# A change to a kernel

A Trainium2 kernel in raw Bass. Each change is traced through the code before it is run; then its result is given, and at the end why.

## The inputs

From the reference program:

~~~python
kernel_name = 'mk_conv_preact_d1_conv_nchw384_r2_1af4f1'
_drawn_inputs = setup_inputs
def setup_inputs(seed: int=0):
    np.random.seed(seed)
    _w = jnp.asarray
    def _rec_inputs():
        import jax
        import jax.numpy as jnp
        _gk = jax.random.key(seed)
        x = -0.0003483 + 1 * jax.random.normal(jax.random.fold_in(_gk, 1), (16, 192, 48, 48), jnp.float32)
        return x
    x = _rec_inputs()
    def _L0_conv_setup():
        import jax, jax.numpy as jnp
        import numpy as np
        EPS = 1e-12
        key = jax.random.key(seed)
        k1, k2, k3 = jax.random.split(key, 3)
        b, c, H, W = (16, 192, 48, 48)
        heads = 8
        x = jax.random.normal(k1, (b, c, H, W), dtype=jnp.float32)
        w_qkv = jax.random.normal(k2, (c, 3 * c), dtype=jnp.float32) / np.sqrt(c)
        temperature = jnp.ones((1, heads, 1, 1), dtype=jnp.float32)
        w_out = jax.random.normal(k3, (c, c), dtype=jnp.float32) / np.sqrt(c)
        b_out = jnp.zeros((c,), dtype=jnp.float32)
        return {'x': x, 'w_qkv': w_qkv, 'temperature': temperature, 'w_out': w_out, 'b_out': b_out}
    _L0_conv_all = _L0_conv_setup()
    _L0_conv_in = {k: v for k, v in _L0_conv_all.items() if k in ('w_qkv', 'temperature', 'w_out', 'b_out')}
    del _L0_conv_all
    return {'x': x, 'L0_conv_w_qkv': _L0_conv_in['w_qkv'], 'L0_conv_temperature': _L0_conv_in['temperature'], 'L0_conv_w_out': _L0_conv_in['w_out'], 'L0_conv_b_out': _L0_conv_in['b_out']}
def setup_inputs(seed=0):
    import zlib
    import numpy as np
    out = dict(_drawn_inputs(seed))
    spreads = {'L0_conv_temperature': (1.0, 0.2), 'L0_conv_b_out': (0.0, 0.1)}
    factors = {}
    for name, (base, spread) in spreads.items():
        noise = np.random.default_rng([zlib.crc32(name.encode()), seed]).standard_normal(out[name].shape)
        drawn = base * np.exp(spread * noise) if base else spread * noise
        out[name] = jnp.asarray(drawn.astype(out[name].dtype))
    for name, factor in factors.items():
        out[name] = (out[name] * factor).astype(out[name].dtype)
    return out
~~~

## The kernel

This version passes the check below. Parts that the changes do not touch are left out, as marked.

~~~python
from contextlib import ExitStack
import numpy as np
import concourse.bass as bass
from concourse import mybir
ALU = mybir.AluOpType
ACT = mybir.ActivationFunctionType
F32 = mybir.dt.float32
F16 = mybir.dt.float16
BF16 = mybir.dt.bfloat16
AX_X = mybir.AxisListType.X
P = 128
HEADS = 8
CG = 6
GN_EPS = 1e-5
NORM_EPS = 1e-12
NX = 3
TOK_RING = 4
RING = 4
LOAD_LAG = 2
AHEAD = 3
XN_RING = 3
GN_COL = 400
X_SCALE = 1 / 8
M_SCALE = 8.0
W_SCALE = 16.0
A_SCALE = 16.0
NORM_FACTOR = W_SCALE * X_SCALE ** 2
LOGIT_FACTOR = NORM_FACTOR / (W_SCALE ** 2 * X_SCALE ** 2)
M_EVAC = M_SCALE / (W_SCALE ** 2 * A_SCALE)
G_C, G_HL, G_B = 192, 256, 448
PE_A = {1: ["spread"], 8: ["v"], 13: ["m"]}
PE_B = {0: ["gram"], 4: ["w0", "sums"], 6: ["w1"], 13: ["scores"], 15: ["norms"]}
ACT_A = {0: ["h6"], 3: ["x7", "x8", "spread", "h7"], 5: ["exp"], 8: ["h8"], 10: ["v"], 15: ["m"]}
ACT_B = ["t0", "t1", "t2", "p0", "p1", 0, "p2", 1, 2, 3, 4, 5, "x6"]
POOL_B = ["power", "p0", "p1", "p2", 0, 1, 2, 3, 4, "norms", 5, 6, 7, 8]
VEC_A = {1: ["diag"], 3: ["soft_in"], 4: ["soft_out"], 12: ["v"], 17: ["m"]}
VEC_B = {0: ["gram", "stats"], 4: ["z", "var"], 6: ["t0", "t1", "scale", "t2"], 11: ["norms"]}
FIRST_PE_A = {16: ["sums"]}
FIRST_PE_B = {0: ["gram"], 2: ["w0"], 7: ["w1", "scores"], 14: ["norms"]}
FIRST_ACT_A = {"start": ["z0", "z1", "z2", "z3", "z4", "z5"], 1: ["z6", "z7"], 2: ["z8"]}
FIRST_ACT_B = [0, "t0", "t1", "t2", "p0", "p1", 1, "p2", 2, 3, 4, 5, "x6"]
FIRST_POOL_B = ["power", 0, "p0", "p1", "p2", 1, "norms", 2, 3, 4, 5, 6, 7, 8]
FIRST_VEC_A = {"start": ["z0", "z1", "z2", "high", "z3", "z4", "low", "bn"], 1: ["z5"], 2: ["z6"], 3: ["z7"], 4:
               ["bn", "bn", "bn", "bn", "z8", "bn", "bn", "bn", "bn", "bn", "bn", "bn", "bn", "bn", "bn"], 13:
               ["stats"], 16: ["var"], 17: ["scale"]}
FIRST_VEC_B = {0: ["gram", "z", "t0", "t1"], 1: ["t2", "norms"]}
BN_A = {6: 1, 8: 3, 9: 1, 10: 1, 13: 2, 15: 2, 16: 1, 17: 4}
BN_B = {}
VECTOR_SLOTS = (1, 2, 3, 14, 16)
LAST_PE_A = {0: ["m"]}
LAST_PE_B = {2: ["gram"], 4: ["w0"], 6: ["w1"], 9: ["scores"], 10: ["norms"], 14: ["spread"], 15: ["v"]}
LAST_ACT_A = {0: ["m"]}
LAST_ACT_B = ["t0", "t1", "p0", "t2", "p1", "p2", "spread", "exp", "v"]
LAST_POOL_B = ["p0", "p1", "p2", "norms"]
LAST_VEC_A = {0: ["m"]}
LAST_VEC_B = {0: ["gram"], 4: ["z"], 6: ["t0", "t1"], 7: ["t2"], 8: ["norms"], 11: ["diag"], 14: ["soft_in",
              "soft_out"], 15: ["v"]}
SUMS_AT = next(n for n, what in PE_B.items() if "sums" in what)
def slot_is_vector(j):
    return j in VECTOR_SLOTS
def preact_attention(nc, x, w_qkv, temperature, w_out, b_out, ident, groups, headmask, out):
    B, C, H, W = x.shape
    N = H * W
    D = C // HEADS
    C1 = C - P
    PAIRS = B // 2
    SLOTS = N // P
    HC = C // 2
    NH = HEADS // 2
    GROUPS = 3
    GW = N // GROUPS
    BW = GW // 2
    TILE = 3 * N
    BN = [(c, min(512, N - c)) for c in range(0, N, 512)]
    NB = len(BN)
    OUTS = [(t, g * GW + k * BW) for g in range(GROUPS) for t in (0, 2, 1) for k in (0, 1)]
    NO = len(OUTS)
    NV = sum(slot_is_vector(j) for j in range(SLOTS))
    NA = SLOTS - NV
    CHUNKS = [(t, g) for g in range(GROUPS) for t in (0, 2, 1)]
    NC_ = len(CHUNKS)
    assert (SLOTS + NO) % RING == 0 and NO % RING == SLOTS % RING
    assert C == 192 and GW % P == 0 and SLOTS % 6 == 0 and PAIRS % 2 == 0
    x_d = x.rearrange("b c h w -> b c (h w)")
    o_d = out.rearrange("b c h w -> b c (h w)")
    with ExitStack() as ctx:
        def sb(name, shape, dt=F32):
            return ctx.enter_context(nc.sbuf_tensor(name, shape, dt))
        def sem(name):
            return ctx.enter_context(nc.semaphore(name))
        x_sb = sb("x_sb", [P, NX * TILE])
        h_sb = sb("h_sb", [P, 2, 3, N], F16)
        l_sb = sb("l_sb", [P, 2, 3, N], F16)
        hl = sb("hl", [P, 2, N], F16)
        xn = sb("xn", [P, XN_RING, GW])
        tok = sb("tok", [P, TOK_RING, 2, 384], F16)
        w0 = sb("w0", [P, 3 * C])
# ... lines 98 to 152 left out
        ml1 = sb("ml1", [P, 3, P], F16)
        st = h_sb[:, 1, :, :].rearrange("p t n -> p (t n)").bitcast(F32)
        st_grp = st[:, 0:6 * P]
        st_id = st[:, 768:896]
        st_wo = st[0:HC, 896:896 + 2 * C].rearrange("p (j c) -> p j c", j=2)
        g_ps = ctx.enter_context(nc.psum_tensor("g_ps", [P, 2, 512], F32))
        s_ps = ctx.enter_context(nc.psum_tensor("s_ps", [P, 2, 512], F32))
        u_ps = ctx.enter_context(nc.psum_tensor("u_ps", [P, RING, 512], F32))
        z_ps = s_ps[:, 1, 0:C].bitcast(F16)
        def slot_ps(j):
            return u_ps[:, j % RING, 0:384].bitcast(F16)
        def block_ps(n):
            return u_ps[:, (SLOTS + n) % RING, 0:BW]
        def sums_ps(first):
            return s_ps[:, 1, GN_COL:GN_COL + 18] if first else u_ps[:, (SLOTS + SUMS_AT + 3) % RING, GN_COL:GN_COL + 18]
        c_group = sem("c_group")
        c_in = sem("c_in")
        set_v = sem("set_v")
        fills = sem("fills")
        wv_tr = sem("wv_tr")
        x_in = [[sem(f"x_in{t}_{m}") for m in (0, 1)] for t in range(3)]
        stored = [sem(f"stored{t}") for t in range(3)]
        hl_in = [sem(f"hl_in{g}") for g in range(GROUPS)]
        bn_done = sem("bn_done")
        aggr = sem("aggr")
# ... lines 178 to 209 left out
        var_ok = sem("var_ok")
        grs_ok = sem("grs_ok")
        soft = sem("soft")
        exp_ok = sem("exp_ok")
        attn_s = sem("attn_s")
        attn = sem("attn")
        v_mm = sem("v_mm")
        vh_ok = sem("vh_ok")
        vl_ok = sem("vl_ok")
        m_mm = sem("m_mm")
        mh_ok = sem("mh_ok")
        ml_ok = sem("ml_ok")
        out_mm = sem("out_mm")
        out_ok = sem("out_ok")
        STAT, GVAR, NORM, SOFT, ATTN = 6, 4, 2, 5, 5
        def need(eng, s, value):
            if not isinstance(value, int) or value > 0:
                eng.wait_ge(s, value)
        class Chain:
            def __init__(self, eng, s, base, length):
                self.eng, self.s, self.base, self.length, self.n = eng, s, base, length, 0
            def then(self, ins):
                ins.then_inc(self.s, 1)
                self.n += 1
                assert self.n <= self.length
                if self.n < self.length:
                    self.eng.wait_ge(self.s, self.base + self.n)
        def xcol(q, t, c, n):
            return x_sb[:, bass.ds((q % NX) * TILE + t * N + c, n)]
        def for_pairs(eng, step):
            for p in range(-1, PAIRS):
                step(p)
        def hooks(p, first, usual, last, last_step):
            at_end = isinstance(p, int) and p == last_step
            return first if isinstance(p, int) and p < 0 else last if at_end else usual
        block = ctx.enter_context(nc.Block())
        @block.sync
        def _(sp):
            def fixed(v):
                return v if isinstance(v, int) else sp.snap(v)
            def places(q):
                return [[fixed((q % NX) * TILE + t * N + g * GW) for t in range(3)] for g in range(GROUPS)]
            def images(q):
                return [fixed(2 * q + b) for b in (0, 1)]
            def ends(at, image, dram, t, c, n):
                rows = [(slice(0, P), slice(0, P), t // 2)] if t != 1 else \
                    [(slice(C1 * b, C1 * b + C1), slice(P, C), b) for b in (0, 1)]
                return [(x_sb[part, bass.ds(at[t], n)],
                         dram[bass.ds(image[b], 1), chan, c:c + n].rearrange("o c n -> (o c) n")) for part, chan, b in rows]
            def load(at, image, par, t, g):
                for chip, dram in ends(at[g], image, x_d, t, g * GW, GW):
                    sp.dma_start(chip, dram).then_inc(x_in[t][par], 16)
            def copy_parts(par, g):
                cols = slice(g * GW, g * GW + GW)
                for b in (0, 1):
                    for i, part in enumerate((h_sb, l_sb)):
                        sp.dma_start(hl[C1 * i:C1 * i + C1, b, cols], part[C1 * b:C1 * b + C1, par, 1, cols]
                                     ).then_inc(hl_in[g], 16)
            def step(p, par, more):
                at, image, done = places(p), images(p), [fixed((p + 1) * NO + 2 * k + 2) for k in range(NC_)]
                image_in = images(p + NX)
                halves = [fixed((p + 1) * NC_ + 3 * g + 3) for g in range(GROUPS)]
                landed = [fixed((p * GROUPS + g + 1) * (32 if t == 1 else 16)) for t, g in CHUNKS]
                for k in range(NC_ + LOAD_LAG):
                    if k < NC_:
                        t, g = CHUNKS[k]
                        sp.wait_ge(out_ok, done[k])
                        for chip, dram in ends(at[g], image, o_d, t, g * GW, GW):
                            sp.dma_start(dram, chip).then_inc(stored[t], 16)
                        if t == 1 and not (isinstance(p, int) and p + 1 == PAIRS):
                            sp.wait_ge(l_ok, halves[g])
                            copy_parts(1 - par, g)
                    if more and k >= LOAD_LAG:
                        t, g = CHUNKS[k - LOAD_LAG]
                        sp.wait_ge(stored[t], landed[k - LOAD_LAG])
                        load(at, image_in, 1 - par, t, g)
            for q in range(NX):
                if q == 1:
                    sp.dma_start(w0[:, :], w_qkv[0:P, :]).then_inc(c_in, 16)
                    sp.dma_start(w1[0:C1, :], w_qkv[P:C, :]).then_inc(c_in, 16)
                    sp.dma_start(w1[C1:P, :], w_qkv[P:C, :]).then_inc(c_in, 16)
                    sp.dma_start(mask[:, :], headmask).then_inc(c_in, 16)
                    sp.dma_start(st_wo, w_out.rearrange("(j p) c -> p j c", j=2)).then_inc(c_in, 16)
                    with nc.allow_non_contiguous_dma(reason="biases and temperatures, once"):
                        sp.dma_start(bias[:, 0:1], b_out[0:P].rearrange("(p o) -> p o", o=1)).then_inc(c_in, 16)
                        sp.dma_start(bias[0:C1, 1:2], b_out[P:C].rearrange("(p o) -> p o", o=1)).then_inc(c_in, 16)
                        sp.dma_start(bias[C1:P, 1:2], b_out[P:C].rearrange("(p o) -> p o", o=1)).then_inc(c_in, 16)
                        t_d = temperature.rearrange("a (j g) b c -> (a b c g) j", j=2)
                        for g in range(NH):
                            sp.dma_start(tmp2[g * D:g * D + D, :], t_d[g:g + 1, :].to_broadcast([D, 2])).then_inc(c_in, 16)
                if q == 2:
                    sp.wait_ge(bn_done, 3)
                for t in (0, 2, 1):
                    for g in range(GROUPS):
                        load(places(q), images(q), q % 2, t, g)
            for g in range(GROUPS):
                sp.wait_ge(l_ok, 3 * g + 3)
                copy_parts(0, g)
            for p in range(PAIRS):
                step(p, p % 2, p + NX < PAIRS)
            for t in range(3):
                sp.wait_ge(stored[t], PAIRS * GROUPS * (32 if t == 1 else 16))
        @block.gpsimd
        def _(pool):
            def split(q, par, cs):
                for c in cs:
                    t, g = CHUNKS[c]
                    cols = slice(g * GW, g * GW + GW)
                    pool.wait_ge(h_ok, q * NC_ + c + 1)
                    if isinstance(q, int) and q == 0:
                        pool.wait_ge(xn0_ok, c + 1)
                    else:
                        pool.wait_ge(xn_ok, (q - 1) * NC_ + c + 1)
                    nc.gpsimd.tensor_tensor(l_sb[:, par, t, cols], xn[:, c % XN_RING, :], h_sb[:, par, t, cols],
                                            ALU.subtract).then_inc(l_ok, 1)
            def group_power(q):
                pool.wait_ge(var_ok, q + 1)
                nc.gpsimd.tensor_tensor(grs[:, :], gvar[:, :], minus_half[:, :].to_broadcast([P, 3]), ALU.pow
                                        ).then_inc(grs_ok, 1)
            def norm_power(q):
                pool.wait_ge(n8_ok, q + 1)
                nc.gpsimd.tensor_tensor(r8[:, :], n8[:, :], minus_half[0:HC, :].to_broadcast([HC, 8]), ALU.pow
                                        ).then_inc(r8_ok, 1)
            def low_product(q, k):
                pool.wait_ge(ph_ok, 3 * q + k + 1)
                nc.gpsimd.tensor_tensor(pl[:, k, :], pf[:, k, :], ph[:, k, :], ALU.subtract).then_inc(pl_ok, 1)
            def step(p, par=None, half=None):
                first = isinstance(p, int) and p < 0
                par = p % 2 if isinstance(p, int) else par
                if first:
                    group_power(0)
                    split(0, 0, range(NC_))
                more, norm_next = (not isinstance(p, int) or p + k < PAIRS for k in (1, 2))
                for what in hooks(p, FIRST_POOL_B, POOL_B, LAST_POOL_B, PAIRS - 2):
                    if isinstance(what, int):
                        if norm_next:
                            split(p + 2, par, [what])
                    elif what == "power":
                        if norm_next:
                            group_power(p + 2)
                    elif more:
                        norm_power(p + 1) if what == "norms" else low_product(p + 1, int(what[1]))
            pool.wait_ge(fills, 1)
            for_pairs(pool, step)
        @block.scalar
        def _(act):
            act.dma_start(st_grp, groups).then_inc(c_group, 16)
            act.dma_start(st_id, ident).then_inc(c_group, 16)
            def chunk_value(q, par, c):
                t, g = CHUNKS[c]
                if c == 0:
                    act.wait_ge(norm, (q + 1) * NORM)
                    if isinstance(q, int) and q == 1:
                        act.wait_ge(set_v, 5)
                need(act, l_ok, q * NC_ + c + 1 - XN_RING)
                nc.scalar.activation(xn[:, c % XN_RING, :], xcol(q, t, g * GW, GW), ACT.Identity,
                                     bias=rb[:, par, 1, t:t + 1], scale=rb[:, par, 0, t:t + 1]).then_inc(xn_ok, 1)
            def chunk_high(q, par, c):
                t, g = CHUNKS[c]
                nc.scalar.activation(h_sb[:, par, t, g * GW:g * GW + GW], xcol(q, t, g * GW, GW), ACT.Identity,
                                     bias=rb[:, par, 1, t:t + 1], scale=rb[:, par, 0, t:t + 1]).then_inc(h_ok, 1)
            def split(q, par, what):
                if isinstance(what, int) and CHUNKS[what][0] == 0 and what // 3 < GROUPS - 1:
                    need(act, out_mm, (q - 2) * NO + (what // 3 + 1) * NO // GROUPS)
                if not isinstance(what, str) or what[0] == "x":
                    chunk_value(q, par, int(str(what)[-1]))
                if not isinstance(what, str) or what[0] == "h":
                    chunk_high(q, par, int(str(what)[-1]))
            def to_tok(q, j):
                act.wait_ge(tr_mm, q * SLOTS + j + 1)
                need(act, gram_mm, q * SLOTS + j + 1 - TOK_RING)
                nc.scalar.copy(tok[:, j % TOK_RING, :, :].rearrange("p b n -> p (b n)"), slot_ps(j)
                               ).then_inc(tok_a, 1)
            def spread_norms(q):
                act.wait_ge(rq_mm, q + 1)
                nc.scalar.copy(rq[:, :, :].rearrange("p a c -> p (a c)"), s_ps[0:HC, 0, 0:4 * HC]).then_inc(rq_ok, 1)
            def exp(q):
                act.wait_ge(soft, (q + 1) * SOFT)
                nc.scalar.activation(ez[:, :, :], lz[:, :, :], ACT.Exp).then_inc(exp_ok, 1)
            def high_v(q):
                for b in (0, 1):
                    act.wait_ge(v_mm, 2 * q + b + 1)
                    nc.scalar.copy(vh[:, b, :], s_ps[0:HC, b, 0:2 * C]).then_inc(vh_ok, 1)
            def high_m(q):
                act.wait_ge(m_mm, 2 * q + 1)
                nc.scalar.mul(mh0[:, :, :].rearrange("p b c -> p (b c)"), s_ps[:, 0, 0:2 * C], M_EVAC).then_inc(mh_ok, 1)
                act.wait_ge(m_mm, 2 * q + 2)
                for b in (0, 1):
                    for i in (0, 1):
                        ins = nc.scalar.mul(mh1[C1 * i:C1 * i + C1, b, :], s_ps[C1 * b:C1 * b + C1, 1, 0:C], M_EVAC)
                ins.then_inc(mh_ok, 1)
            def small_gram(q):
                act.wait_ge(gram_mm, (q + 1) * SLOTS)
                for b in (0, 1):
                    nc.scalar.copy(e16[:, b, :], g_ps[:, b, G_C:512]).then_inc(e_ok, 1)
            def high_gram(q):
                for b in (0, 1):
                    act.wait_ge(gfull, 2 * q + b + 1)
                    nc.scalar.copy(q16[:, b, 0, :], g_ps[:, b, 0:256]).then_inc(gh_ok, 1)
            def high_t(q, k):
                src = g_ps[:, k, :] if k < 2 else s_ps[:, 0, :]
                act.wait_ge(t_mm, 3 * q + k + 1)
                nc.scalar.copy(tq[:, k, 0, :], src[:, 0:C]).then_inc(th_ok, 1)
            def high_p(q, k):
                act.wait_ge(pf_ok, 3 * q + k + 1)
                nc.scalar.copy(ph[:, k, :], pf[:, k, :]).then_inc(ph_ok, 1)
# ... lines 416 to 418 left out
            def of_chunk(what):
                return isinstance(what, int) or what[0] in "xh"
            def step(p, par=None, half=None):
                first = isinstance(p, int) and p < 0
                loop = not isinstance(p, int)
                par = p % 2 if not loop else par
                gram, small, norm_next = loop or p + 1 < PAIRS, not first, loop or p + 2 < PAIRS
                for j in (["start"] if first else []) + list(range(SLOTS)):
                    if j != "start" and gram and not slot_is_vector(j):
                        to_tok(p + 1, j)
                    for what in hooks(p, FIRST_ACT_A, ACT_A, LAST_ACT_A, PAIRS - 1).get(j, ()):
                        if first:
                            if str(what)[0] == "z":
                                if what == "z0":
                                    act.wait_ge(norm, NORM)
                                chunk_high(0, 0, int(what[1:]))
                            else:
                                split(1, 1, what)
                        elif of_chunk(what):
                            if gram:
                                split(p + 1, 1 - par, what)
                        elif small:
                            small_steps[what](p)
                if gram:
                    small_gram(p + 1)
                    high_gram(p + 1)
                for what in hooks(p, FIRST_ACT_B, ACT_B, LAST_ACT_B, PAIRS - 2):
                    if of_chunk(what):
                        if norm_next:
                            split(p + 2, par, what)
                    elif gram:
                        small_steps[what](p + 1)
            for_pairs(act, step)
        @block.vector
        def _(dve):
            V = nc.vector
            V.memset(minus_half[:, :], -0.5).then_inc(out_ok, NO)
            V.memset(ones[:, 0:1], 1.0)
            V.memset(ones[0:C1, 1:2], 1.0)
            V.memset(ones[C1:P, 1:2], 0.0)
            V.memset(ones[0:C1, 2:3], 0.0)
            V.memset(ones[C1:P, 2:3], 1.0)
            V.memset(wl1[C1:P, :], 0.0)
            for z in (wkh1, wkl1):
                V.memset(z[C1:P, 0, :], 0.0)
                V.memset(z[0:C1, 1, :], 0.0)
            V.memset(ml1[:, :, :], 0.0).then_inc(fills, 1)
            qk = slice(0, 2 * C)
            def group_constants():
                dve.wait_ge(c_group, 32)
                V.tensor_copy(grp[:, :, :].rearrange("p a m -> p (a m)"), st_grp)
                V.tensor_copy(id16[:, :], st_id)
                V.tensor_copy(id32[:, :], st_id[0:HC, 0:HC]).then_inc(set_v, 1)
            def high_constants():
                dve.wait_ge(c_in, 16 * (8 + NH))
                V.tensor_copy(mask16[:, :], mask[:, :])
                V.tensor_scalar(temp4[:, 0:2], tmp2[:, :], LOGIT_FACTOR, None, ALU.mult)
                V.tensor_scalar(temp4[:, 2:4], tmp2[:, :], LOGIT_FACTOR, None, ALU.mult)
                V.tensor_copy(bias[:, 2:3], bias[:, 0:1])
                V.tensor_scalar(wh0[:, :], w0[:, qk], W_SCALE, None, ALU.mult)
                V.tensor_scalar(wh1[:, :], w1[:, qk], W_SCALE, None, ALU.mult)
                for b in (0, 1):
                    V.tensor_scalar(wkh1[C1 * b:C1 * b + C1, b, :], w1[C1 * b:C1 * b + C1, C:2 * C], W_SCALE, None, ALU.mult)
                V.tensor_scalar(woh[:, :, 0:C], st_wo, W_SCALE, None, ALU.mult)
                V.tensor_scalar(woh[:, :, C:C + P], st_wo[:, :, 0:P], W_SCALE, None, ALU.mult).then_inc(set_v, 1)
            def low_constants():
                dve.wait_ge(set_v, 2)
                dve.wait_ge(fills, 1)
                def low(dst, src, hi):
                    return V.scalar_tensor_tensor(out=dst, in0=src, scalar=W_SCALE, in1=hi, op0=ALU.mult, op1=ALU.subtract)
                low(wl0[:, :], w0[:, qk], wh0[:, :])
                low(wl1[0:C1, :], w1[0:C1, qk], wh1[0:C1, :])
                for b in (0, 1):
                    r = slice(C1 * b, C1 * b + C1)
                    low(wkl1[r, b, :], w1[r, C:2 * C], wkh1[r, b, :])
                low(wol[:, :, 0:C], st_wo, woh[:, :, 0:C])
                low(wol[:, :, C:C + P], st_wo[:, :, 0:P], woh[:, :, C:C + P]).then_inc(set_v, 1)
                dve.wait_ge(wv_tr, 1)
                wv_ps = s_ps[0:HC, 0, 0:2 * C].rearrange("p (j c) -> p j c", j=2)
                V.tensor_scalar(wvh[:, :, :], wv_ps, W_SCALE, None, ALU.mult).then_inc(set_v, 1)
                dve.wait_ge(set_v, 4)
                low(wvl[:, :, :], wv_ps, wvh[:, :, :]).then_inc(set_v, 1)
            def piece(q, par, half, k):
                t, (c, w) = (0, 2, 1)[k // NB], BN[k % NB]
                if k % NB == 0:
                    dve.wait_ge(x_in[t][par], (half + 1) * GROUPS * (32 if t == 1 else 16))
                ins = V.bn_stats(bnst[:, t, 6 * (k % NB):6 * (k % NB) + 6], xcol(q, t, c, w))
                if k % NB == NB - 1:
                    ins.then_inc(bn_done, 1)
            def channel_stats(q):
                dve.wait_ge(bn_done, 3 * q + 3)
                V.memset(msq[:, :], 0.0)
                for t in range(3):
                    V.bn_aggr(mv[:, t, :], bnst[:, t, :]).then_inc(aggr, 1)
                dve.wait_ge(aggr, 3 * q + 3)
                ch = Chain(dve, stat, q * STAT, STAT)
                ch.then(V.tensor_tensor(msq[:, :], mv[:, :, 0], mv[:, :, 0], ALU.mult))
                ch.then(V.tensor_tensor(mv[:, :, 1], mv[:, :, 1], msq[:, :], ALU.add))
                ch.then(V.tensor_copy(parts[:, 0, :, :], mv[:, :, :]))
                ch.then(V.tensor_tensor(res1[:, :, :], mv[:, :, :], parts[:, 0, :, :], ALU.subtract))
                ch.then(V.tensor_copy(parts[:, 1, :, :], res1[:, :, :]))
                ch.then(V.tensor_tensor(parts[:, 2, :, :], res1[:, :, :], parts[:, 1, :, :], ALU.subtract))
            def chunk_value(c):
                t, g = CHUNKS[c]
                if c == 0:
                    dve.wait_ge(norm, NORM)
                need(dve, l_ok, c + 1 - XN_RING)
                V.tensor_scalar(xn[:, c % XN_RING, :], xcol(0, t, g * GW, GW), rb[:, 0, 0, t:t + 1], rb[:, 0, 1, t:t + 1],
                                ALU.mult, ALU.add).then_inc(xn0_ok, 1)
            def group_variance(q, first):
                dve.wait_ge(gn_mm, q + 1)
                ch = Chain(dve, gstep, q * GVAR, GVAR)
                ch.then(V.tensor_reduce(gsum[:, :, :],
                                        sums_ps(first).rearrange("p (t a s) -> p t s a", t=3, a=3),
                                        AX_X, ALU.add))
                ch.then(V.tensor_scalar(gsum[:, :, :], gsum[:, :, :], 1 / CG, None, ALU.mult))
                ch.then(V.tensor_tensor(gvar[:, :], gsum[:, :, 0], gsum[:, :, 0], ALU.mult))
                ch.then(V.tensor_tensor(gvar[:, :], gsum[:, :, 1], gvar[:, :], ALU.subtract))
                dve.wait_ge(gstep, (q + 1) * GVAR)
                V.tensor_scalar(gvar[:, :], gvar[:, :], GN_EPS, GN_EPS, ALU.add, ALU.max).then_inc(var_ok, 1)
            def scale_shift(q, par):
                dve.wait_ge(grs_ok, q + 1)
                need(dve, h_ok, (q - 1) * NC_)
                ch = Chain(dve, norm, q * NORM, NORM)
                ch.then(V.tensor_scalar(rb[:, par, 0, :], grs[:, :], X_SCALE, None, ALU.mult))
                ch.then(V.scalar_tensor_tensor(out=rb[:, par, 1, :], in0=gsum[:, :, 0], scalar=-1.0, in1=rb[:, par, 0, :],
                                               op0=ALU.mult, op1=ALU.mult))
            def to_tok(q, j):
                dve.wait_ge(tr_mm, q * SLOTS + j + 1)
                need(dve, gram_mm, q * SLOTS + j + 1 - TOK_RING)
                V.tensor_copy(tok[:, j % TOK_RING, :, :].rearrange("p b n -> p (b n)"), slot_ps(j)
                              ).then_inc(tok_v, 1)
            def norms(q):
                dve.wait_ge(nrm_mm, q + 1)
                V.tensor_scalar(n8[:, :], s_ps[0:HC, 0, 0:8], NORM_EPS ** 2 * NORM_FACTOR, None, ALU.max
                                ).then_inc(n8_ok, 1)
            def diagonals(q):
                dve.wait_ge(r8_ok, q + 1)
                V.tensor_tensor(dq[:, :, :], r8[:, 4:8].unsqueeze(2).to_broadcast([HC, 4, HC]),
                                id32[:, :].unsqueeze(1).to_broadcast([HC, 4, HC]), ALU.mult).then_inc(dq_ok, 1)
                V.tensor_tensor(rk[:, :], r8[:, 0:4], temp4[:, :], ALU.mult).then_inc(rk_ok, 1)
            def softmax_in(q):
                dve.wait_ge(rq_ok, q + 1)
                dve.wait_ge(s_mm, q + 1)
                dve.wait_ge(rk_ok, q + 1)
                ch = Chain(dve, soft, q * SOFT, SOFT)
                ch.then(V.tensor_tensor(lg[:, :, :].rearrange("p a c -> p (a c)"), s_ps[0:HC, 1, 0:4 * HC],
                                        rq[:, :, :].rearrange("p a c -> p (a c)"), ALU.mult))
                ch.then(V.tensor_reduce(lz[:, :, :], lg[:, :, :].rearrange("p a (g d) -> p a d g", g=NH), AX_X, ALU.add))
                ch.then(V.tensor_tensor(lz[:, :, :], lz[:, :, :], rk[:, :].unsqueeze(2).to_broadcast([HC, 4, D]), ALU.mult))
                ch.then(V.tensor_reduce(mx[:, :], lz[:, :, :], AX_X, ALU.max))
                ch.then(V.tensor_tensor(lz[:, :, :], lz[:, :, :], mx[:, :].unsqueeze(2).to_broadcast([HC, 4, D]),
                                        ALU.subtract))
# ... lines 572 to 589 left out
            def low_v(q):
                for b in (0, 1):
                    dve.wait_ge(vh_ok, 2 * q + b + 1)
                    V.tensor_tensor(vl[:, b, :], s_ps[0:HC, b, 0:2 * C], vh[:, b, :], ALU.subtract).then_inc(vl_ok, 1)
            def low_m(q):
                def lowm(dst, src, hi):
                    return V.scalar_tensor_tensor(out=dst, in0=src, scalar=M_EVAC, in1=hi, op0=ALU.mult, op1=ALU.subtract)
                dve.wait_ge(mh_ok, 2 * q + 1)
                lowm(ml0[:, :, :].rearrange("p b c -> p (b c)"), s_ps[:, 0, 0:2 * C],
                     mh0[:, :, :].rearrange("p b c -> p (b c)")).then_inc(ml_ok, 1)
                dve.wait_ge(mh_ok, 2 * q + 2)
                l1 = ml1[:, :, :].rearrange("p t c -> p (t c)")
                lowm(l1[0:C1, 0:C], s_ps[0:C1, 1, 0:C], mh1[0:C1, 0, :])
                lowm(l1[C1:P, C:2 * C], s_ps[C1:P, 1, 0:C], mh1[C1:P, 1, :]).then_inc(ml_ok, 1)
            def low_gram(q):
                for b in (0, 1):
                    dve.wait_ge(gh_ok, 2 * q + b + 1)
                    V.tensor_tensor(q16[:, b, 1, :], g_ps[:, b, 0:256], q16[:, b, 0, :], ALU.subtract
                                    ).then_inc(gl_ok, 1)
            def z_copy(q):
                dve.wait_ge(z_mm, q + 1)
                V.tensor_copy(z16[:, :, :].rearrange("p b c -> p (b c)"), z_ps).then_inc(z_ok, 1)
            def low_t(q, k):
                src = g_ps[:, k, :] if k < 2 else s_ps[:, 0, :]
                dve.wait_ge(th_ok, 3 * q + k + 1)
                w = (w0 if k < 2 else w1)[:, qk]
                V.tensor_tensor(pf[:, k, :], src[:, 0:2 * C], w, ALU.mult).then_inc(pf_ok, 1)
                V.tensor_tensor(tq[:, k, 1, :], src[:, 0:C], tq[:, k, 0, :], ALU.subtract).then_inc(tl_ok, 1)
            def result(q, n):
                (t, c), w = OUTS[n], BW
                dve.wait_ge(out_mm, q * NO + n + 1)
                xs = xcol(q, t, c, w)
                V.scalar_tensor_tensor(out=xs, in0=block_ps(n), scalar=bias[:, t:t + 1], in1=xs,
                                       op0=ALU.add, op1=ALU.add).then_inc(out_ok, 1)
            small_steps = {"gram": low_gram, "z": z_copy, "t0": lambda q: low_t(q, 0), "t1": lambda q: low_t(q, 1),
                           "t2": lambda q: low_t(q, 2), "norms": norms, "diag": diagonals, "soft_in": softmax_in,
                           "soft_out": softmax_out, "v": low_v, "m": low_m}
            def step(p, par=None, half=None):
                first = isinstance(p, int) and p < 0
                loop = not isinstance(p, int)
                if not loop:
                    par, half = p % 2, p // 2
                if first:
                    for k in range(3 * NB):
                        piece(0, 0, 0, k)
                        if k == NB - 1:
                            group_constants()
                    channel_stats(0)
                    group_variance(0, True)
                    scale_shift(0, 0)
                gram, small, norm_next = loop or p + 1 < PAIRS, not first, loop or p + 2 < PAIRS
                pieces = list(range(3 * NB)) if norm_next else []
                def partial(count):
                    for _ in range(count if pieces else 0):
                        piece(p + 2, par, half + 1, pieces.pop(0))
                def first_step(what):
                    if what[0] == "z":
                        chunk_value(int(what[1:]))
                    elif what == "bn":
                        partial(1)
                    else:
                        {"high": high_constants, "low": low_constants}[what]()
                for what in FIRST_VEC_A["start"] if first else ():
                    first_step(what)
                def norm_step(what):
                    if what == "scale":
                        scale_shift(p + 2, par)
                    elif what == "var":
                        group_variance(p + 2, first)
                    else:
                        channel_stats(p + 2)
                for j in range(SLOTS):
                    if gram and slot_is_vector(j):
                        to_tok(p + 1, j)
                    for what in hooks(p, FIRST_VEC_A, VEC_A, LAST_VEC_A, PAIRS - 1).get(j, ()):
                        if what in ("stats", "var", "scale"):
                            if norm_next:
                                norm_step(what)
                        elif first:
                            first_step(what)
                        elif small:
                            small_steps[what](p)
                    partial(0 if first else BN_A.get(j, 0))
                for n in range(NO):
                    if small:
                        result(p, n)
                    for what in hooks(p, FIRST_VEC_B, VEC_B, LAST_VEC_B, PAIRS - 2).get(n, ()):
                        if what in ("stats", "var", "scale"):
                            if norm_next:
                                norm_step(what)
                        elif gram:
                            small_steps[what](p + 1)
                    partial(0 if first else BN_B.get(n, 0))
                assert not pieces
            for_pairs(dve, step)
        @block.tensor
        def _(pe):
            def mm(dst, lhs, rhs, start, stop=False):
                return nc.tensor.matmul(dst, lhs, rhs, start=start, stop=stop, skip_group_check=True)
            def transpose_wv():
                pe.wait_ge(c_in, 16 * (8 + NH))
                for j in (0, 1):
                    cols = slice(2 * C + HC * j, 2 * C + HC * j + HC)
                    nc.tensor.transpose(s_ps[0:HC, 0, C * j:C * j + P], w0[:, cols], st_id)
                    last = nc.tensor.transpose(s_ps[0:HC, 0, C * j + P:C * j + C], w1[0:C1, cols], st_id[0:C1, 0:C1])
                last.then_inc(wv_tr, 1)
            def group_sums(q, first):
                pe.wait_ge(stat, (q + 1) * STAT)
                if not first:
                    pe.wait_ge(out_ok, (q - 1) * NO + SUMS_AT)
                dst_ps = sums_ps(first)
                for dst, srcs in ((0, ((0, 0), (1, 4))), (1, ((1, 1), (0, 2), (2, 3))), (2, ((2, 0), (1, 5)))):
                    for k, (src, g) in enumerate(srcs):
                        last = mm(dst_ps[:, 6 * dst:6 * dst + 6], grp[:, g, :],
                                  parts[:, :, src, :], k == 0, k == len(srcs) - 1)
                last.then_inc(gn_mm, 1)
            def in_tok(q, j):
                before = sum(slot_is_vector(k) for k in range(j))
                if slot_is_vector(j):
                    pe.wait_ge(tok_v, q * NV + before + 1)
                else:
                    pe.wait_ge(tok_a, q * NA + j - before + 1)
            def transposes(q, par, j):
                if j < RING:
                    need(pe, out_ok, (q - 1) * NO + NO - RING + j + 1)
                else:
                    in_tok(q, j - RING)
                if j * P % GW == 0:
                    pe.wait_ge(h_ok, q * NC_ + 3 * (j * P // GW) + 3)
                    pe.wait_ge(l_ok, q * NC_ + 3 * (j * P // GW) + 3)
                bank = slot_ps(j).rearrange("p (b n) -> p b n", b=2)
                px = slice(P * j, P * j + P)
                for b in (0, 1):
                    nc.tensor.transpose(bank[:, b, 0:P], h_sb[:, par, 2 * b, px], id16[:, :])
                    nc.tensor.transpose(bank[:, b, 256:384], l_sb[:, par, 2 * b, px], id16[:, :])
                nc.tensor.transpose(bank[:, :, P:P + C1], h_sb[:, par, 1, px], id16[:, :])
                nc.tensor.transpose(bank[:, :, P + C1:P + 2 * C1], l_sb[:, par, 1, px], id16[:, :]).then_inc(tr_mm, 1)
            def gram(q, j):
                in_tok(q, j)
# ... lines 729 to 739 left out
            def finish_gram(q):
                for b in (0, 1):
                    pe.wait_ge(e_ok, 2 * q + b + 1)
                    bank, e = g_ps[:, b, :], e16[:, b, :]
                    mm(bank[:, 0:P], e[:, 128:256], id16[:, :], False)
                    mm(bank[:, 0:P], id16[:, :], e[:, 128:256], False)
                    mm(bank[:, P:C], id16[:, :], e[:, 64:128], False)
                    mm(bank[:, P:C], id16[:, :], e[:, 256:320], False)
                    mm(bank[0:C1, G_C:G_C + C1], e[C1:P, 0:C1], id16[C1:P, C1:P], False)
                    mm(bank[0:C1, G_C:G_C + C1], id16[C1:P, C1:P], e[C1:P, 0:C1], False, True).then_inc(gfull, 1)
            def gram_weights(q, ready):
# ... lines 751 to 773 left out
                if ready:
                    last.then_inc(t_mm, 1)
                    return
                for b in (0, 1):
                    for i in (0, 1):
                        rows = slice(C1 * i, C1 * i + C1)
                        nc.tensor.transpose(z_ps[rows, C * b:C * b + P], q16[:, b, i, P:C], id16[:, :])
                        last = nc.tensor.transpose(z_ps[rows, C * b + P:C * b + C], q16[0:C1, b, i, C:256],
                                                   id16[0:C1, 0:C1])
                last.then_inc(z_mm, 1)
            def norms(q):
                pe.wait_ge(ph_ok, 3 * q + 3)
                pe.wait_ge(pl_ok, 3 * q + 3)
                pe.wait_ge(tl_ok, 3 * q + 3)
                for m in range(8):
                    b, j = m // 2 % 2, m % 2
                    cols = slice((C if m < 4 else 0) + HC * j, (C if m < 4 else 0) + HC * j + HC)
                    terms = [(ph[:, b, cols], 0), (pl[:, b, cols], 0), (ph[:, 2, cols], 1 + b), (pl[:, 2, cols], 1 + b)]
                    for k, (lhs, o) in enumerate(terms):
                        last = mm(s_ps[0:HC, 0, m:m + 1], lhs, ones[:, o:o + 1], k == 0, k == 3)
                last.then_inc(nrm_mm, 1)
            def scores(q):
                pe.wait_ge(tl_ok, 3 * q + 3)
                for b in (0, 1):
                    for j in (0, 1):
                        kc = slice(HC * j, HC * j + HC)
                        wk = slice(C + HC * j, C + HC * j + HC)
                        dst = s_ps[0:HC, 1, HC * (2 * b + j):HC * (2 * b + j) + HC]
                        terms = [(wh0[:, wk], tq[:, b, 0, kc]), (wh0[:, wk], tq[:, b, 1, kc]), (wl0[:, wk], tq[:, b, 0, kc]),
                                 (wkh1[:, b, kc], tq[:, 2, 0, kc]), (wkh1[:, b, kc], tq[:, 2, 1, kc]),
                                 (wkl1[:, b, kc], tq[:, 2, 0, kc])]
                        for k, (lhs, rhs) in enumerate(terms):
                            last = mm(dst, lhs, rhs, k == 0, k == 5)
                last.then_inc(s_mm, 1)
            def spread_norms(q):
                pe.wait_ge(dq_ok, q + 1)
                mm(s_ps[0:HC, 0, 0:4 * HC], mask[:, :], dq[:, :, :].rearrange("p a c -> p (a c)"), True, True
                   ).then_inc(rq_mm, 1)
            def attn_values(q):
                pe.wait_ge(attn, (q + 1) * ATTN)
                for b in (0, 1):
                    for j in (0, 1):
                        a_hi, a_lo = (ax[:, i, 2 * b + j, :, :].rearrange("p g d -> p (g d)") for i in (0, 1))
                        dst = s_ps[0:HC, b, C * j:C * j + C]
                        mm(dst, a_hi, wvh[:, j, :], True)
                        mm(dst, a_hi, wvl[:, j, :], False)
                        last = mm(dst, a_lo, wvh[:, j, :], False, True)
                    last.then_inc(v_mm, 1)
            def folded_weights(q):
                pe.wait_ge(vl_ok, 2 * q + 2)
                for b in (0, 1):
                    for j in (0, 1):
                        c0 = C * j
                        dst = s_ps[:, 0, C * b:C * b + C]
                        mm(dst, vh[:, b, c0:c0 + P], woh[:, j, 0:C], j == 0)
                        mm(dst, vh[:, b, c0:c0 + P], wol[:, j, 0:C], False)
                        last = mm(dst, vl[:, b, c0:c0 + P], woh[:, j, 0:C], False, j == 1)
                last.then_inc(m_mm, 1)
                for j in (0, 1):
                    for k in range(3):
                        for b in (0, 1):
                            v, wo = ((vh, woh), (vh, wol), (vl, woh))[k]
                            last = mm(s_ps[C1 * b:C1 * b + C1, 1, 0:C], v[:, b, C * j + P:C * j + C],
                                      wo[:, j, P * b:P * b + C], j == 0 and k == 0, j == 1 and k == 2)
                last.then_inc(m_mm, 1)
            def result(q, par, n, sums):
                (t, c), w = OUTS[n], BW
                if n == 0:
                    pe.wait_ge(ml_ok, 2 * q + 2)
                if n >= RING:
                    pe.wait_ge(out_ok, (q + 1) * NO + n - RING + 1)
                elif isinstance(q, int) and q == PAIRS - 1:
                    pe.wait_ge(out_ok, q * NO + NO - RING + (n + SLOTS) % RING + 1)
                if sums:
                    pe.wait_ge(gstep, (q + 2) * GVAR + 1)
                if n % (NO // GROUPS) == 0:
                    pe.wait_ge(hl_in[n // (NO // GROUPS)], (q + 1) * 64)
                dst = block_ps(n)
                h, l = (a[:, par, :, c:c + w] for a in (h_sb, l_sb))
                if t != 1:
                    b = t // 2
                    mm(dst, mh0[:, b, 0:P], h[:, t, :], True)
                    mm(dst, mh0[:, b, 0:P], l[:, t, :], False)
                    mm(dst, mh1[:, b, C1 * b:C1 * b + P], hl[:, b, c:c + w], False)
                    mm(dst, ml0[:, b, 0:P], h[:, t, :], False)
                    mm(dst, ml1[:, t, :], h[:, 1, :], False, True).then_inc(out_mm, 1)
                else:
                    mm(dst, ml1[:, 1, :], h[:, 1, :], True)
                    for b in (0, 1):
                        mm(dst[C1 * b:C1 * b + C1, :], mh1[:, b, P - P * b:C - P * b], hl[:, b, c:c + w], False)
                    for k, (m, a) in enumerate(((mh0, h), (mh0, l), (ml0, h))):
                        for b in (0, 1):
                            last = mm(dst[C1 * b:C1 * b + C1, :], m[:, b, P:C], a[:, 2 * b, :], False, k == 2)
                    last.then_inc(out_mm, 1)
            small_steps = {"gram": finish_gram, "w0": lambda q: gram_weights(q, False),
                           "w1": lambda q: gram_weights(q, True), "scores": scores, "norms": norms,
                           "spread": spread_norms, "v": attn_values, "m": folded_weights}
            def step(p, par=None, half=None):
                first = isinstance(p, int) and p < 0
                loop = not isinstance(p, int)
                par = p % 2 if not loop else par
                if first:
                    pe.wait_ge(set_v, 1)
                    group_sums(0, True)
                    transpose_wv()
                more, small, norm_next = loop or p + 1 < PAIRS, not first, loop or p + 2 < PAIRS
                if more:
                    for j in range(AHEAD):
                        transposes(p + 1, 1 - par, j)
                for j in range(SLOTS):
                    if more:
                        gram(p + 1, j)
                        if j + AHEAD < SLOTS:
                            transposes(p + 1, 1 - par, j + AHEAD)
                    for what in hooks(p, FIRST_PE_A, PE_A, LAST_PE_A, PAIRS - 1).get(j, ()):
                        if what == "sums":
                            if norm_next:
                                group_sums(p + 2, first)
                        elif small:
                            small_steps[what](p)
                if first:
                    pe.wait_ge(set_v, 5)
                    pe.wait_ge(fills, 1)
                for n in range(NO):
                    if small:
                        result(p, par, n, norm_next and n == SUMS_AT + 3)
                    for what in hooks(p, FIRST_PE_B, PE_B, LAST_PE_B, PAIRS - 2).get(n, ()):
                        if what == "sums":
                            if norm_next:
                                group_sums(p + 2, first)
                        elif more:
                            small_steps[what](p + 1)
            for_pairs(pe, step)
def constants():
    C, C1 = 192, 64
    channel = [np.arange(P), P + np.arange(P) % C1, np.arange(P)]
    image = [np.zeros(P, int), np.arange(P) // C1, np.ones(P, int)]
    grp = np.zeros((P, 6, P), np.float32)
    for n, (src, dst) in enumerate(((0, 0), (1, 1), (0, 1), (2, 1), (1, 0), (1, 2))):
        grp[:, n, :] = ((channel[src] // CG)[:, None] == (channel[dst] // CG)[None]) & \
            (image[src][:, None] == image[dst][None])
    head = np.arange(C // 2) // (C // HEADS)
    return {"ident": np.eye(P, dtype=np.float32), "groups": grp.reshape(P, 6 * P),
            "headmask": (head[:, None] == head[None]).astype(np.float32)}
_INS = ['x', 'L0_conv_w_qkv', 'L0_conv_temperature', 'L0_conv_w_out', 'L0_conv_b_out']
_OUTS = [((16, 192, 48, 48), 'float32')]
def kernel(**inputs):
# ... lines 921 to 928 left out
    for name, a in given.items():
        arrays[f"in_{name}_dram"] = a
        args.append(nc.dram_tensor(f"in_{name}_dram", a.shape, _mybir.dt.from_np(a.dtype), kind="ExternalInput").ap())
    for i, (shape, dtype) in enumerate(_OUTS):
        dt = _mybir.dt.from_np(_np.dtype(dtype))
        args.append(nc.dram_tensor(f"out_{i}_dram", shape, dt, kind="ExternalOutput").ap())
    preact_attention(nc, *args)
    r = _run(nc, [arrays], core_ids=[0])
    got = tuple(r.results[0][f"out_{i}_dram"] for i in range(len(_OUTS)))
    return got[0]
~~~

## The check

Each version is built for the chip and then run in the instruction-level simulator with its race detector on. The run must end, and the outputs must be finite and agree with the reference within bounds. A version can fail by a data race, a semaphore race, a deadlock, NaN or inf, wrong values, a read of memory that it has not written, or a refusal by the build. The simulator fills memory that was never written with NaN and refuses most reads of bytes that still belong to an earlier tile. The race detector takes semaphore waits and drains, with what follows from them, as order. Queue order serves between TensorE's matmuls and transposes, except in the row-tile case below; on another engine it does not order a compute instruction's write after an earlier compute instruction's read, whatever the distance. It also counts as data races, when nothing orders them, two engines on one PSUM bank and 32-partition quadrant, reads included; two matmuls from different row tiles of one tiling mode into one bank and quadrant; and two Pool instructions in which different Q7 cores both read or both write the same 16 partitions, the cores being counted from each operand's start partition. A wait on an engine's compute instruction covers its earlier compute instructions. Most reads of SBUF or PSUM bytes last written under another tensor's name are refused, padding included.

## Change 1, to the kernel above

~~~diff
--- before.py
+++ after.py
@@ -252,30 +252,29 @@
             def images(q):
                 return [fixed(2 * q + b) for b in (0, 1)]
             def ends(at, image, dram, t, c, n):
-                rows = [(slice(0, P), slice(0, P), t // 2)] if t != 1 else \
-                    [(slice(C1 * b, C1 * b + C1), slice(P, C), b) for b in (0, 1)]
-                return [(x_sb[part, bass.ds(at[t], n)],
-                         dram[bass.ds(image[b], 1), chan, c:c + n].rearrange("o c n -> (o c) n")) for part, chan, b in rows]
+                if t != 1:
+                    return x_sb[:, bass.ds(at[t], n)], dram[bass.ds(image[t // 2], 1), 0:P, c:c + n].rearrange("o c n -> (o c) n")
+                return (x_sb[:, bass.ds(at[1], n)],
+                        dram[bass.ds(image[0], 2), P:C, c:c + n])
             def load(at, image, par, t, g):
-                for chip, dram in ends(at[g], image, x_d, t, g * GW, GW):
-                    sp.dma_start(chip, dram).then_inc(x_in[t][par], 16)
+                chip, dram = ends(at[g], image, x_d, t, g * GW, GW)
+                sp.dma_start(chip, dram).then_inc(x_in[t][par], 16)
             def copy_parts(par, g):
                 cols = slice(g * GW, g * GW + GW)
-                for b in (0, 1):
-                    for i, part in enumerate((h_sb, l_sb)):
-                        sp.dma_start(hl[C1 * i:C1 * i + C1, b, cols], part[C1 * b:C1 * b + C1, par, 1, cols]
-                                     ).then_inc(hl_in[g], 16)
+                for i, part in enumerate((h_sb, l_sb)):
+                    sp.dma_start(hl[C1 * i:C1 * i + C1, :, cols].rearrange("c b n -> b c n"),
+                                 part[:, par, 1, cols].rearrange("(b c) n -> b c n", b=2)).then_inc(hl_in[g], 16)
             def step(p, par, more):
                 at, image, done = places(p), images(p), [fixed((p + 1) * NO + 2 * k + 2) for k in range(NC_)]
                 image_in = images(p + NX)
                 halves = [fixed((p + 1) * NC_ + 3 * g + 3) for g in range(GROUPS)]
-                landed = [fixed((p * GROUPS + g + 1) * (32 if t == 1 else 16)) for t, g in CHUNKS]
+                landed = [fixed((p * GROUPS + g + 1) * 16) for t, g in CHUNKS]
                 for k in range(NC_ + LOAD_LAG):
                     if k < NC_:
                         t, g = CHUNKS[k]
                         sp.wait_ge(out_ok, done[k])
-                        for chip, dram in ends(at[g], image, o_d, t, g * GW, GW):
-                            sp.dma_start(dram, chip).then_inc(stored[t], 16)
+                        chip, dram = ends(at[g], image, o_d, t, g * GW, GW)
+                        sp.dma_start(dram, chip).then_inc(stored[t], 16)
                         if t == 1 and not (isinstance(p, int) and p + 1 == PAIRS):
                             sp.wait_ge(l_ok, halves[g])
                             copy_parts(1 - par, g)
@@ -308,7 +307,7 @@
             for p in range(PAIRS):
                 step(p, p % 2, p + NX < PAIRS)
             for t in range(3):
-                sp.wait_ge(stored[t], PAIRS * GROUPS * (32 if t == 1 else 16))
+                sp.wait_ge(stored[t], PAIRS * GROUPS * 16)
         @block.gpsimd
         def _(pool):
             def split(q, par, cs):
@@ -501,7 +500,7 @@
             def piece(q, par, half, k):
                 t, (c, w) = (0, 2, 1)[k // NB], BN[k % NB]
                 if k % NB == 0:
-                    dve.wait_ge(x_in[t][par], (half + 1) * GROUPS * (32 if t == 1 else 16))
+                    dve.wait_ge(x_in[t][par], (half + 1) * GROUPS * 16)
                 ins = V.bn_stats(bnst[:, t, 6 * (k % NB):6 * (k % NB) + 6], xcol(q, t, c, w))
                 if k % NB == NB - 1:
                     ins.then_inc(bn_done, 1)
@@ -847,7 +846,7 @@
                 if sums:
                     pe.wait_ge(gstep, (q + 2) * GVAR + 1)
                 if n % (NO // GROUPS) == 0:
-                    pe.wait_ge(hl_in[n // (NO // GROUPS)], (q + 1) * 64)
+                    pe.wait_ge(hl_in[n // (NO // GROUPS)], (q + 1) * 32)
                 dst = block_ps(n)
                 h, l = (a[:, par, :, c:c + w] for a in (h_sb, l_sb))
                 if t != 1:
~~~

### Trace

1. The diff, hunk by hunk.
 - `ends`: for t != 1 it returns one pair of patterns, `x_sb[:, ...]` against `0:P` channels of one image. For t == 1 it returns one pair: `x_sb[:, bass.ds(at[1], n)]` and `dram[bass.ds(image[0], 2), P:C, c:c + n]`.
 - `load`: one DMA per chunk, +16 on `x_in[t][par]`.
 - `copy_parts`: two DMAs instead of four, from `h_sb`/`l_sb` into `hl`, with both operands rearranged to `b c n`; +16 each on `hl_in[g]`.
 - `landed`: 16 per chunk for every t. Stores: one DMA per chunk, +16 on `stored[t]`.
 - Final wait: `PAIRS * GROUPS * 16` on `stored[t]`.
 - `piece`: `x_in` wait without the 32 case.
 - `result` in the tensor block: `hl_in` wait from 64 to 32 per pair.

2. Semaphore counts for `x_in`. One pair gives three groups, so 3 * 16 = 48 per t. `piece` waits for `(half + 1) * GROUPS * 16`: 48 for q = 0 and 1, 96 for q = 2 and 3, 192 for q = 6 and 7. Can increments of pair q + 2 fill the count of pair q? Before q = 2, `sp.wait_ge(bn_done, 3)` shows that the statistics of pair 0 were taken, after their waits. Later, pair p + 3 loads only behind `stored[t]` of pair p, which follows results of step p on the vector queue; the pieces of pair p + 1 were issued in step p - 1, before those results. The parity sets therefore do not mix.

3. Semaphore counts for `stored`. Chunk (t, g) of pair p waits `(p * GROUPS + g + 1) * 16`: 16 for p = 0, g = 0; 144 for p = 2, g = 2. Could a younger store of the same t contribute? Stores of one t are three positions apart in `CHUNKS`, and `LOAD_LAG` is 2, so at the wait for k - 2 the newest store is k, and k + 1 is not issued. The last pairs load nothing, and their only later wait is the total 8 * 3 * 16 = 384, equal to all 24 stores per t. That count matches exactly.

4. Semaphore counts for `hl_in`. Two DMAs per group per pair give 32; the wait is `(q + 1) * 32`, so 32 for pair 0 and 256 for pair 7. The copy for pair p + 1, group g is issued after `sp.wait_ge(out_ok, done[k])` for chunk t = 1 of group g. With g = 0, k = 2, p = 0 that is 18 + 4 + 2 = 24, meaning six results of pair 0, the whole of group 0. Those matmuls come after the wait for 32, and they have read `hl` columns 0 to 767. The overwrite is therefore ordered, and no increment arrives before the earlier wait has passed.

5. Source readiness for the copy. Prologue: `sp.wait_ge(l_ok, 3 * g + 3)`; each Pool subtraction reads `h_sb` after `pool.wait_ge(h_ok, ...)`, so both halves of the group are written. In the steps the same `halves[g]` wait stays. Nothing was lost with the merged instructions.

6. DRAM side for t == 1. `bass.ds(image[0], 2)` with image[0] = 2q covers images 2q and 2q + 1; for q = 7 that is 14 and 15 of 16, in bounds. The DRAM pattern has shape [2, 64, 768], strides 192 * 2304, 2304, 1; the chip pattern is [128, 768]. Element counts agree, 98304 each, and the walk order gives image 0 to partitions 0 to 63 and image 1 to 64 to 127, which is what two DMAs did. Does the DMA builder accept two operands of unequal rank? The printed code never relied on it: each old pair was 2-D on both sides. The Trainium skill does not say. The SBUF operand itself keeps its partitions in dim 0, so its addressing is sound. This remains an open point on the build side.

7. SBUF source of `copy_parts`. `part[:, par, 1, cols]` has row length 2 * 3 * 2304 = 13824 elements. After `"(b c) n -> b c n"` the pattern is [64 * 13824, 2], [13824, 64], [1, 768]. Dim 0 steps 64 partitions with count 2, and the 64-partition run is a later dim. The DMA page of the Trainium skill states that the DGE takes the partition from dim 0 only and applies later steps inside that partition's row. Read that way, c = 1 asks for bytes 27648 further in partition 0 rather than partition 1; c = 63 lies about 1.7 MB along, beyond any 224 KiB partition. The access is thus not a legal way to name those 128 partitions.

8. SBUF destination of `copy_parts`. `hl[C1 * i:C1 * i + C1, :, cols]` has row length 2 * 2304 = 4608. After `"c b n -> b c n"` the pattern is [2304, 2], [4608, 64], [1, 768]. Dim 0 is now the free dimension b, whose step 2304 is half a row, no whole partition step at all. The partition dimension has moved to dim 1. The same page says that the compiler rejects the plain transposed form of such an SBUF side (NCC_IBIR661/662), while other forms build and mis-address. This destination puts a free dim in front of the partition dim, which is closest to the transposed form. The exemption for a destination walked through a shape register does not apply: `cols` and `par` are Python integers here, as `for_pairs` and `range(PAIRS)` use ints.

9. Would a flat reading rescue it? In flat indexing source (b, c, n) is partition 64b + c and destination is partition 64i + c, half b, identical with the four old DMAs. A builder and simulator that work flat would give right values. Against that stand two operands per call, six calls per two pairs, that break the dim 0 rule, the destination with a dim 0 step that is not even a row. Otherwise, a simulator that follows the chip would see unwritten or foreign bytes, or wrong `hl` data.

10. Remaining places. t != 1 loads and stores are unchanged in shape. `hl` readers in `result` use `hl[:, b, c:c + w]` under the same name. No space is added. `gram`, `gram_weights`, `kernel` and `softmax_out` are partly left out and not touched.

11. Weighing. The counts and orders all hold, so races and deadlock are not the concern. The riskiest access is the `hl` destination with its partition dim behind a free dim, met while the kernel is being built, together with the source whose 64 partitions sit in dim 1, and a lesser doubt about the unequal ranks. The forecast is a refusal by the build; a flat treatment, which would let it pass, is the main alternative, then wrong data.

Verdict before the run: the build refuses it (chance of passing: 36 in 100).

### Result

The version was refused by the build.

~~~text
AssertionError: Cannot rearrange SBTensorHandle or PSumTensorHandle across different partitions
  line 934, in kernel: preact_attention(nc, *args)
  line 246, in preact_attention: @block.sync
  line 306, in _: copy_parts(0, g)
  line 265, in copy_parts: sp.dma_start(hl[C1 * i:C1 * i + C1, :, cols].rearrange("c b n -> b c n"),
~~~

## Trying a fix

Steps 7 and 8 found it: line 265, reached from `copy_parts(0, g)`, rearranges SBUF partitions, and the message refuses that, its quoted call cut after `hl`. Neither operand may be rearranged, so each image half needs its own DMA: four per group, and the `hl_in` wait counts 64.

~~~diff
--- before.py
+++ after.py
@@ -262,7 +262,8 @@
             def copy_parts(par, g):
                 cols = slice(g * GW, g * GW + GW)
-                for i, part in enumerate((h_sb, l_sb)):
-                    sp.dma_start(hl[C1 * i:C1 * i + C1, :, cols].rearrange("c b n -> b c n"),
-                                 part[:, par, 1, cols].rearrange("(b c) n -> b c n", b=2)).then_inc(hl_in[g], 16)
+                for b in (0, 1):
+                    for i, part in enumerate((h_sb, l_sb)):
+                        sp.dma_start(hl[C1 * i:C1 * i + C1, b, cols], part[C1 * b:C1 * b + C1, par, 1, cols]
+                                     ).then_inc(hl_in[g], 16)
             def step(p, par, more):
                 at, image, done = places(p), images(p), [fixed((p + 1) * NO + 2 * k + 2) for k in range(NC_)]
@@ -847,5 +848,5 @@
                     pe.wait_ge(gstep, (q + 2) * GVAR + 1)
                 if n % (NO // GROUPS) == 0:
-                    pe.wait_ge(hl_in[n // (NO // GROUPS)], (q + 1) * 32)
+                    pe.wait_ge(hl_in[n // (NO // GROUPS)], (q + 1) * 64)
                 dst = block_ps(n)
                 h, l = (a[:, par, :, c:c + w] for a in (h_sb, l_sb))
~~~

Each copy again takes one block of 64 partitions on both sides, and 4 * 16 = 64 matches the wait. The merged loads and stores stay, at 16 per chunk. Their unequal ranks, [128, 768] against [2, 64, 768], remain the risk. The prologue issues every load of three pairs before `copy_parts(0, g)`, so the builder has already taken those loads; the store direction and the simulator's walk order are still untried, a modest doubt. Chance of passing: 87 in 100.

The patched version passed the check.

The pass confirms that the build takes the four copies and, with the wait at 64, that order and values hold in the check; the patched version was not run on a chip. The fault is cured and no order added, but the merged `hl` copies are given up. "Neither operand may be rearranged" goes beyond the run: line 265 is the destination's, and the source's rearrange was not reached. It is also stricter than the message, which refuses only a rearrange across partitions: the passing kernel rearranges `h_sb` by "p t n -> p (t n)". Nor is the quoted call cut right after `hl`: it shows that operand with its `rearrange`.

## Why change 1 failed

The builder's rule decides: an SBUF or PSUM tensor may not be rearranged "across different partitions". It comes from the message, and it agrees with the Trainium skill's DMA page, which takes the partition from dim 0 only. Before the change, a loop over `b` gave each DMA one block of 64 partitions in dim 0 on both sides, with no rearrange.

On a chip. The build refuses this version, so no program exists and nothing reaches a chip.

The trace in hindsight. The forecast was right. Step 8 decided it: "The partition dimension has moved to dim 1." The refusal is the builder's own assertion, not the NCC_IBIR661/662 that step 8 compared it with.

Step 9 miscounts with "two operands per call, six calls per two pairs". `copy_parts` issues two `dma_start` calls per group, hence six per pair and twelve per two pairs.

The doubt in step 6 about unequal ranks, [128, 768] against [2, 64, 768], is settled for the check: the patched version keeps that `ends` for loads and stores. The result also closes step 9's flat reading for the destination. Step 7's source operand stays untested.

To carry over. When a change rearranges an SBUF or PSUM tensor, as in merging DMAs, check that each `rearrange` leaves its partition dimension whole and first. A 3-D pattern on the DRAM side, as in `ends`, passed here.
